# Reworked start of the first layer: two early row tiles normalised from ScalarE sums, and a hand-ordered prologue on all engines

A Trainium2 kernel in raw Bass, reviewed for correctness before it was run.

## The reference

~~~python
import numpy as np
import jax
import jax.numpy as jnp
def _softmax(x, axis=-1):
    return jax.nn.softmax(x, axis=axis)
def _gelu(x):
    return jax.nn.gelu(x, approximate=True)
def _silu(x):
    return jax.nn.silu(x)
def _sigmoid(x):
    return jax.nn.sigmoid(x)
def _layernorm(x, axis=-1, eps=1e-05):
    m = jnp.mean(x, axis=axis, keepdims=True)
    v = jnp.var(x, axis=axis, keepdims=True)
    return (x - m) / jnp.sqrt(v + eps)
def _scatter_add(tgt, idx, src, axis=0):
    return tgt.at[idx].add(src)
def _segment_sum(src, seg, n):
    return jax.ops.segment_sum(src, seg, n)
kernel_name = 'mk_adj_preln_d2_adj_r2_83f32d'
def setup_inputs(seed: int=0):
    np.random.seed(seed)
    _w = jnp.asarray
    def _rec_inputs():
        import jax
        import jax.numpy as jnp
        _gk = jax.random.key(seed)
        x = 0.5 + 0.2887 * jax.random.normal(jax.random.fold_in(_gk, 1), (2048, 512), jnp.float32)
        _a = jax.random.bernoulli(jax.random.fold_in(_gk, 2), 0.000976562, (2048, 2048))
        _a = jnp.logical_or(_a, jnp.eye(2048, dtype=bool))
        _af = _a.astype(jnp.float32)
        _af = _af * jax.random.uniform(jax.random.fold_in(_gk, 3), (2048, 2048), jnp.float32, 0.05, 1)
        adj = _af
        return (x, adj)
    x, adj = _rec_inputs()
    def _L0_gnn_setup():
        import jax, jax.numpy as jnp
        import numpy as np
        NBITS = 4
        N_NODES = 4096
        IN_F = 512
        OUT_F = 512
        def _act_quant(x, alpha, b):
            n = float(2 ** b - 1)
            xd = x / alpha
            xc = jnp.minimum(xd, 1.0)
            xq = jnp.round(xc * n) / n
            return xq * alpha
        def _weight_quant(w, alpha, b):
            n = float(2 ** b - 1)
            wd = w / alpha
            wc = jnp.clip(wd, -1.0, 1.0)
            wq = jnp.round(jnp.abs(wc) * n) / n * jnp.sign(wc)
            return wq * alpha
        key = jax.random.key(seed)
        k1, k2, k3 = jax.random.split(key, 3)
        stdv = 1.0 / np.sqrt(OUT_F)
        inp = {'input': jax.random.uniform(k1, (N_NODES, IN_F), dtype=jnp.float32), 'adj': jax.random.uniform(k2, (N_NODES, N_NODES), dtype=jnp.float32), 'adj_scaling_factor': jnp.float32(2.0), 'weight': jax.random.uniform(k3, (IN_F, OUT_F), minval=-stdv, maxval=stdv, dtype=jnp.float32), 'wgt_alpha': jnp.float32(3.0), 'act_alpha': jnp.float32(1.0), 'act_alpha2': jnp.float32(1.0)}
        return inp
    _L0_gnn_all = _L0_gnn_setup()
    _L0_gnn_in = {k: v for k, v in _L0_gnn_all.items() if k in ('adj_scaling_factor', 'weight', 'wgt_alpha', 'act_alpha', 'act_alpha2')}
    del _L0_gnn_all
    def _L1_gnn_setup():
        import jax, jax.numpy as jnp
        import numpy as np
        N, H, E, HEADS = (1500, 512, 10000, 8)
        DK = H // HEADS
        key = jax.random.key(seed)
        k1, k2, k3, k4 = jax.random.split(key, 4)
        inst_feature = jax.random.normal(k1, (N, H), dtype=jnp.float32)
        rel_pair_index = jax.random.randint(k2, (E, 2), 0, N, dtype=jnp.int64)
        agg = jnp.zeros((N, N), dtype=jnp.float32)
        agg = agg.at[rel_pair_index[:, 0], rel_pair_index[:, 1]].set(1.0)
        agg = agg.at[jnp.arange(N), jnp.arange(N)].set(1.0)
        std = float(np.sqrt(2.0 / (H + DK)))
        Wq = jax.random.normal(k3, (H, H), dtype=jnp.float32) * std
        Wk = jax.random.normal(k4, (H, H), dtype=jnp.float32) * std
        bq = jnp.zeros((H,), dtype=jnp.float32)
        bk = jnp.zeros((H,), dtype=jnp.float32)
        return {'inst_feature': inst_feature, 'aggregator_matrix': agg, 'rel_pair_index': rel_pair_index, 'Wq': Wq, 'bq': bq, 'Wk': Wk, 'bk': bk}
    _L1_gnn_all = _L1_gnn_setup()
    _L1_gnn_in = {k: v for k, v in _L1_gnn_all.items() if k in ('rel_pair_index', 'Wq', 'bq', 'Wk', 'bk')}
    del _L1_gnn_all
    return {'x': x, 'adj': adj, 'L0_gnn_adj_scaling_factor': _L0_gnn_in['adj_scaling_factor'], 'L0_gnn_weight': _L0_gnn_in['weight'], 'L0_gnn_wgt_alpha': _L0_gnn_in['wgt_alpha'], 'L0_gnn_act_alpha': _L0_gnn_in['act_alpha'], 'L0_gnn_act_alpha2': _L0_gnn_in['act_alpha2'], 'L1_gnn_rel_pair_index': _L1_gnn_in['rel_pair_index'], 'L1_gnn_Wq': _L1_gnn_in['Wq'], 'L1_gnn_bq': _L1_gnn_in['bq'], 'L1_gnn_Wk': _L1_gnn_in['Wk'], 'L1_gnn_bk': _L1_gnn_in['bk']}
def reference(x, adj, L0_gnn_adj_scaling_factor, L0_gnn_weight, L0_gnn_wgt_alpha, L0_gnn_act_alpha, L0_gnn_act_alpha2, L1_gnn_rel_pair_index, L1_gnn_Wq, L1_gnn_bq, L1_gnn_Wk, L1_gnn_bk):
    import jax
    import jax.numpy as jnp
    def _L0_gnn_ref(input, adj, adj_scaling_factor, weight, wgt_alpha, act_alpha, act_alpha2):
        import jax, jax.numpy as jnp
        import numpy as np
        NBITS = 4
        N_NODES = 4096
        IN_F = 512
        OUT_F = 512
        def _act_quant(x, alpha, b):
            n = float(2 ** b - 1)
            xd = x / alpha
            xc = jnp.minimum(xd, 1.0)
            xq = jnp.round(xc * n) / n
            return xq * alpha
        def _weight_quant(w, alpha, b):
            n = float(2 ** b - 1)
            wd = w / alpha
            wc = jnp.clip(wd, -1.0, 1.0)
            wq = jnp.round(jnp.abs(wc) * n) / n * jnp.sign(wc)
            return wq * alpha
        bit = NBITS
        wb = bit - 1
        mean = jax.lax.stop_gradient(jnp.mean(weight))
        std = jax.lax.stop_gradient(jnp.std(weight, ddof=1))
        w_norm = (weight - mean) / std
        weight_q = _weight_quant(w_norm, wgt_alpha, wb)
        x = _act_quant(input, act_alpha, bit)
        wgt_delta = wgt_alpha / (2 ** (bit - 1) - 1)
        act_delta = act_alpha / (2 ** bit - 1)
        support = jnp.matmul(x / act_delta, weight_q / wgt_delta)
        support = support * act_delta * wgt_delta
        support = jax.nn.relu(support)
        support_q = _act_quant(support, act_alpha2, bit)
        support_delta = act_alpha2 / (2 ** bit - 1)
        output = jnp.matmul(adj / adj_scaling_factor, support_q / support_delta)
        return output * adj_scaling_factor * support_delta
    def _L1_gnn_ref(inst_feature, aggregator_matrix, rel_pair_index, Wq, bq, Wk, bk):
        import jax, jax.numpy as jnp
        import numpy as np
        N, H, E, HEADS = (1500, 512, 10000, 8)
        DK = H // HEADS
        n = inst_feature.shape[0]
        sub = rel_pair_index[:, 0]
        obj = rel_pair_index[:, 1]
        q = (inst_feature[sub] @ Wq.T + bq).reshape(-1, HEADS, DK)
        k = (inst_feature[obj] @ Wk.T + bk).reshape(-1, HEADS, DK)
        att = ((q * k).sum(-1) / np.sqrt(DK)).T.astype(inst_feature.dtype)
        scores = jnp.zeros((HEADS, n, n), dtype=inst_feature.dtype)
        scores = scores.at[:, sub, obj].set(att)
        mask = (1.0 - aggregator_matrix).astype(bool)
        scores = jnp.where(mask[None], -jnp.inf, scores)
        di = jnp.arange(n)
        scores = scores.at[:, di, di].set(1e-07)
        attn = jax.nn.softmax(scores, axis=2)
        aggregator_factor = attn.sum(axis=0) / HEADS
        return aggregator_factor @ inst_feature
    h = jnp.maximum(_layernorm(x, axis=-1), 0.0)
    x = x + _L0_gnn_ref(h, adj, L0_gnn_adj_scaling_factor, L0_gnn_weight, L0_gnn_wgt_alpha, L0_gnn_act_alpha, L0_gnn_act_alpha2)
    h = jnp.maximum(_layernorm(x, axis=-1), 0.0)
    x = x + _L1_gnn_ref(h, adj, L1_gnn_rel_pair_index, L1_gnn_Wq, L1_gnn_bq, L1_gnn_Wk, L1_gnn_bk)
    return x
_drawn_inputs = setup_inputs
def setup_inputs(seed=0):
    import zlib
    import numpy as np
    out = dict(_drawn_inputs(seed))
    spreads = {'L1_gnn_bq': (0.0, 0.1), 'L1_gnn_bk': (0.0, 0.1)}
    factors = {}
    for name, (base, spread) in spreads.items():
        noise = np.random.default_rng([zlib.crc32(name.encode()), seed]).standard_normal(out[name].shape)
        drawn = base * np.exp(spread * noise) if base else spread * noise
        out[name] = jnp.asarray(drawn.astype(out[name].dtype))
    for name, factor in factors.items():
        out[name] = (out[name] * factor).astype(out[name].dtype)
    return out
~~~

## The kernel before

This version passed the check below.

Parts that the change does not touch are left out, as marked.

~~~python
from contextlib import ExitStack
import concourse.bass as bass
from concourse import mybir
ALU = mybir.AluOpType
ACT = mybir.ActivationFunctionType
AX_X = mybir.AxisListType.X
F32 = mybir.dt.float32
F32R = mybir.dt.float32r
BF16 = mybir.dt.bfloat16
U8 = mybir.dt.uint8
I16 = mybir.dt.int16
I32 = mybir.dt.int32
P = 128
EPS = 1e-5
ACT_LEVELS = 15.0
WGT_LEVELS = 7.0
BELOW_ONE = 1.0 - 2.0**-24
S_SCALE, S_WA, S_AA, S_AA2 = range(4)
C_RSC, C_RWA, C_RAA, C_RAA2, C_QIN, C_SUP0, C_SUP, C_OUT0, C_OUT, C_W = range(10)
W_MEAN, W_D, W_SQ, W_VAR, W_INV, W_ROOT, W_SCALE, W_BIAS = range(8)
def gnn_kernel(nc, x, adj, adj_t, weight, scalars, pairs, wq_t, bq, wk_t, bk, is_pair, out):
    N, D = x.shape
    T = N // P
    KD = D // P
    GT = 4
    G = T // GT
    CHUNK = T * P
    PIECE = CHUNK // 4
    NE = pairs.shape[0]
    EP = next(p for p in range(P, 0, -1) if NE % p == 0)
    EC = NE // EP
    HEADS = 8
    DK = D // HEADS
    LAG = 2
    WARM_SUMS, WARM_FIRST, WARM_T, WARM_S = 14, 14, (12, 4), (0, 12)
    RAW = 7
    PARTS = 3
    RING = 4
    ctx = ExitStack()
    with ctx:
        def sb(name, shape, dt):
            return ctx.enter_context(nc.sbuf_tensor(name, shape, dt))
        def ps(name, shape, dt):
            return ctx.enter_context(nc.psum_tensor(name, shape, dt))
        def align(at):
            return (at + 31) // 32 * 32
        def over(name, shape, dt, at):
            return nc.alloc_sbuf_tensor_at(name, shape, dt, offset=at)
        def sem(name):
            return ctx.enter_context(nc.semaphore(name))
        x_sb = sb("x_sb", [P, T, D], F32)
        sup_at = align(nc.sbuf_base)
        sup = sb("sup", [P, T, D], F32R)
# ... lines 54 to 65 left out
        z_sup = sb("z_sup", [P, 2, D], I16)
        junk = sb("junk", [P, CHUNK], U8)
        ident = sb("ident", [P, P], BF16)
        ones = sb("ones", [P, P], F32)
        sc = sb("sc", [P, 4], F32)
        cn = sb("cn", [P, 10], F32)
        below = sb("below", [P, 1], F32)
        screen = sb("screen", [P, T], F32)
        ones_row = sb("ones_row", [P, 2], F32)
        flag = sb("flag", [P, 1], I32)
        w_st = sb("w_st", [P, KD, 6], F32)
        w_half = sb("w_half", [P, 2], F32)
        w_mv = sb("w_mv", [P, 2], F32)
        w_sm = sb("w_sm", [P, 8], F32)
        x0s = sb("x0s", [P, 2], F32)
        st = sb("st", [P, T + 1, 6], F32)
        mv = sb("mv", [P, T, 2], F32)
        ve = sb("ve", [P, T], F32)
        rv = sb("rv", [P, T], F32)
        rs = sb("rs", [P, T], F32)
        nt = sb("nt", [P, T], F32)
        nm = sb("nm", [P, T], F32)
        row = 4 * N
        kT = over("kT", [P, KD, N], F32, sup_at)
        qT = over("qT", [P, KD, N], F32, parts_at)
        wqT_sb = over("wqT_sb", [P, KD, D], F32, parts_at + 4 * row)
        wkT_sb = over("wkT_sb", [P, KD, D], F32, parts_at + 5 * row)
# ... lines 93 to 108 left out
        psT_i = [acc[4][:, :].bitcast(I16)[:, 0:D], acc[5][:, :].bitcast(I16)[:, 0:D]]
        first_ln = [(0, 1), (1, 1)] + [(t, 2) for t in range(2, T, 2)]
        second_ln = [(0, GT)] + [(t, 1) for t in range(GT, T)]
        FIRST = len(first_ln)
        x_loads = [(0, 1), (1, 1), (2, 2)] + [(g * GT, GT) for g in range(1, G)]
        x_in = [sem(f"x_in{n}") for n in range(len(x_loads))]
        w_in = [sem(f"w_in{k}") for k in range(KD)]
        sc_in = sem("sc_in")
        adj_in = [sem(f"adj_in{b}") for b in range(RAW)]
        const_ready = sem("const_ready")
        ident_zero = sem("ident_zero")
        dve_chain = sem("dve_chain")
        pool_chain = sem("pool_chain")
        w_sum = sem("w_sum")
        w_tot = sem("w_tot")
        w_var = sem("w_var")
        w_sd = sem("w_sd")
        w_scale = sem("w_scale")
        w_bias = sem("w_bias")
        w_rounded = sem("w_rounded")
        wq_ready = sem("wq_ready")
        consts_ready = sem("consts_ready")
        x0_summed = sem("x0_summed")
        x0_squared = sem("x0_squared")
        x0_var = sem("x0_var")
        var_ready = sem("var_ready")
        nm_ready = sem("nm_ready")
        inverse_ready = sem("inverse_ready")
        root_ready = sem("root_ready")
        r_ready = sem("r_ready")
        relu_ready = sem("relu_ready")
        hq_ready = sem("hq_ready")
        hqT_in_psum = sem("hqT_in_psum")
        hqT_ready = sem("hqT_ready")
        sup_in_psum = sem("sup_in_psum")
        z_ready = sem("z_ready")
        sup_ready = sem("sup_ready")
# ... lines 146 to 187 left out
        g_out_stored = sem("g_out_stored")
        def ws(i):
            return w_sm[:, i:i + 1]
        def wait_hi(eng, k):
# ... lines 192 to 206 left out
        last_halves = [(acc[(T - 1) % 8], halves[0]), (acc[(T - 3) % 8], halves[1])]
        def first_no(t):
            return next(n + 1 for n, (a, m) in enumerate(first_ln) if a <= t < a + m)
        def second_no(t):
            return FIRST + next(n + 1 for n, (a, m) in enumerate(second_ln) if a <= t < a + m)
        block = ctx.enter_context(nc.Block())
        def general(eng):
            eng.wait_ge(flag_ready, 1)
            return eng.If(eng.value_load(flag[0:1, 0:1]) > 0)
        def one_ahead(eng, *sems):
            for s, step in sems:
                eng.sem_inc(s, step)
        @block.sync
        def _(sp):
            def load_x(n):
                a, m = x_loads[n]
                sp.dma_start(x_sb[:, a:a + m, :],
                             x[a * P:(a + m) * P, :].rearrange("(t p) d -> p t d", p=P)).then_inc(x_in[n], 16)
            def load_w(k):
                sp.dma_start(w_sb[:, k, :], weight[k * P:(k + 1) * P, :]).then_inc(w_in[k], 16)
            def load_adj(k):
                if k >= RAW:
                    wait_lo(sp, k - RAW)
                    sp.wait_ge(screened, k - RAW + 1)
                sp.dma_start(raw[:, k % RAW, :], adj_t[k]).then_inc(adj_in[k % RAW], 16)
            def store(t):
                for n, cols in enumerate([slice(0, D)] if t < T - 1 else halves):
                    if t < T - 1:
                        sp.wait_ge(out_ready, t + 1)
                    else:
                        sp.wait_ge(last_out_ready, n + 1)
                    sp.dma_start(out[t * P:(t + 1) * P, cols], ring[:, t % RING, cols]).then_inc(out_stored[t % RING], 16)
            load_x(0)
            for k in range(KD):
                load_w(k)
            load_x(1)
            load_x(2)
            load_adj(0)
            load_x(3)
            load_adj(1)
            load_x(4)
            load_adj(2)
            load_x(5)
            for k in range(3, RAW):
                load_adj(k)
            nxt = RAW
            for s in range(GT, T):
                upto = min(T, RAW + 2 * (s - GT + 1))
                while nxt < upto:
                    load_adj(nxt)
                    nxt += 1
                for t in (range(GT) if s == GT else [s - 1]):
                    store(t)
            sp.wait_ge(flag_ready, 1)
# ... lines 261 to 284 left out
        def _(act):
            def split_piece(p):
                k, q = p // 4, p % 4
                if q == 0:
                    act.wait_ge(adj_in[k % RAW], 16 * (k // RAW + 1))
                    wait_part_free(act, k)
                cols = slice(q * PIECE, (q + 1) * PIECE)
                nc.scalar.activation(hi[:, k % PARTS, cols], raw[:, k % RAW, cols], ACT.Copy).then_inc(hi_piece, 1)
            def split_hi(k):
                act.wait_ge(adj_in[k % RAW], 16 * (k // RAW + 1))
                wait_part_free(act, k)
                nc.scalar.activation(hi[:, k % PARTS, :], raw[:, k % RAW, :], ACT.Copy).then_inc(hi_ready, 1)
            def root(n, a, m):
                act.wait_ge(inverse_ready, n)
                nc.scalar.activation(rs[:, a:a + m], rv[:, a:a + m], ACT.Sqrt).then_inc(root_ready, 1)
            def screen_ones(k):
                act.wait_ge(adj_in[k % RAW], 16 * (k // RAW + 1))
                if k:
                    act.wait_ge(screened, k)
                nc.scalar.activation(junk[:, :], raw[:, k % RAW, :], ACT.Relu, bias=below[:, :],
                                     accum_out=screen[:, k:k + 1]).then_inc(screened, 1)
            def relu1(j):
                act.wait_ge(nm_ready, first_no(j))
                if j >= RING:
                    act.wait_ge(hq_ready, j - RING + 1)
                nc.scalar.activation(ring[:, j % RING, :], x_sb[:, j, :], ACT.Relu,
                                     bias=nm[:, j:j + 1]).then_inc(relu_ready, 1)
            def copy_T(j):
                act.wait_ge(hqT_in_psum, j + 1)
                if j >= 2:
                    act.wait_ge(sup_in_psum, j - 1)
                nc.scalar.activation(h_qT[:, j % 2, :], psT_i[j % 2], ACT.Copy).then_inc(hqT_ready, 1)
            def relu_sup(j):
                act.wait_ge(sup_in_psum, j + 1)
                if j >= 2:
                    act.wait_ge(sup_ready, j - 1)
                nc.scalar.activation(z_sup[:, j % 2, :], ps_S[j % 2][:, :], ACT.Relu,
                                     scale=cn[:, C_SUP:C_SUP + 1]).then_inc(z_ready, 1)
            def relu2(t):
                act.wait_ge(nm_ready, second_no(t))
                if t >= RING:
                    act.wait_ge(out_stored[t % RING], 16 * (t // RING))
                nc.scalar.activation(ring[:, t % RING, :], x_sb[:, t, :], ACT.Relu,
                                     bias=nm[:, t:t + 1]).then_inc(yp_ready, 1)
            def round_w(k):
                nc.scalar.activation(w_i[:, k, :], w_sb[:, k, :], ACT.Identity, bias=ws(W_BIAS),
                                     scale=ws(W_SCALE)).then_inc(w_rounded, 1)
            act.dma_start(sc[:, :], scalars.partition_broadcast(P)).then_inc(sc_in, 16)
            act.wait_ge(x_in[0], 16)
            nc.scalar.activation(junk[:, 0:D], x_sb[:, 0, :], ACT.Copy, accum_out=x0s[:, 0:1]).then_inc(x0_summed, 1)
            act.wait_ge(nm_ready, 1)
            nc.scalar.activation(junk[:, 0:D], x_sb[:, 0, :], ACT.Square, bias=nm[:, 0:1],
                                 accum_out=x0s[:, 1:2]).then_inc(x0_squared, 1)
            relu1(0)
            root(1, *first_ln[0])
            act.wait_ge(w_var, 1)
            W = D * D
            nc.scalar.activation(ws(W_ROOT), ws(W_INV), ACT.Sqrt, scale=-(W - 1.0) / W).then_inc(w_sd, 1)
            root(2, *first_ln[1])
            relu1(1)
            act.wait_ge(w_bias, 1)
            round_w(2)
            for j in range(T + LAG):
                if j < T:
                    copy_T(j)
                if j == 0:
                    round_w(3)
                if j % 2 == 0 and j + 2 < T:
                    n = first_no(j + 2)
                    root(n, *first_ln[n - 1])
                if j + 2 < T:
                    relu1(j + 2)
                if 1 <= j <= T:
                    relu_sup(j - 1)
                if j < T - 2:
                    split_piece(j)
                elif j <= T:
                    split_piece(2 * j - T + 2)
                    split_piece(2 * j - T + 3)
                if j == T + 1:
                    split_hi(GT + 1)
            act.wait_ge(const_ready, 3)
            seen = 0
            for s in range(GT, T):
                a, m = second_ln[s - GT]
                if s + 2 < T:
                    split_hi(s + 2)
                upto = min(s + 3, T, 2 * (s - GT + 1))
                if seen < upto:
                    screen_ones(seen)
                    seen += 1
                root(FIRST + 1 + s - GT, a, m)
                for t in range(a, a + m):
                    relu2(t)
# ... lines 379 to 381 left out
            assert seen == T
            root(FIRST + len(second_ln), T - 1, 1)
            with general(act):
                one_ahead(act, (g_qk_ready, 1))
# ... lines 386 to 395 left out
                with act.Fori(0, T) as t:
                    for h in range(HEADS):
                        act.wait_ge(g_max_ready, t * HEADS + (h + 1))
                        nc.scalar.activation(raw[:, 2, :], raw[:, 2, :], ACT.Exp, bias=soft[:, 1:2],
                                             accum_out=soft[:, 2:3]).then_inc(g_exp_ready, 1)
                    act.wait_ge(g_attnT_in_psum, t + 2)
                    act.wait_ge(g_out_in_psum, t + 1)
                    for b in range(KD):
                        ins = nc.scalar.activation(attn_T[:, b * D:(b + 1) * D], acc[b][:, :], ACT.Copy)
                    ins.then_inc(g_attnT_ready, 1)
        @block.gpsimd
        def _(pool):
            nc.gpsimd.memset(ident[:, :], 0.0).then_inc(ident_zero, 1)
            nc.gpsimd.memset(ones[:, :], 1.0).then_inc(const_ready, 1)
            pool.wait_ge(ident_zero, 1)
            nc.gpsimd.affine_select(out=ident[:, :], in_=ident[:, :], compare_op=ALU.not_equal, fill=1.0,
                                    base=0, pattern=[[-1, P]], channel_multiplier=1).then_inc(const_ready, 1)
            nc.gpsimd.memset(below[:, :], -BELOW_ONE).then_inc(const_ready, 1)
            done = [0]
            def chain(ins):
                done[0] += 1
                ins.then_inc(pool_chain, 1)
                pool.wait_ge(pool_chain, done[0])
            def negated_mean(n, a, m):
                pool.wait_ge(var_ready, n - 1)
                nc.gpsimd.tensor_scalar(nm[:, a:a + m], mv[:, a:a + m, 0], -1.0, None, ALU.mult).then_inc(nm_ready, 1)
            def refine(n, a, m, layer):
                r, v, q = rs[:, a:a + m], ve[:, a:a + m], nt[:, a:a + m]
                pool.wait_ge(root_ready, n)
                chain(nc.gpsimd.tensor_tensor(q, r, r, ALU.mult))
                chain(nc.gpsimd.tensor_tensor(q, q, v, ALU.mult))
                chain(nc.gpsimd.tensor_scalar(q, q, -0.5, 1.5, ALU.mult, ALU.add))
                ins = nc.gpsimd.tensor_tensor(r, r, q, ALU.mult)
                if layer == 0:
                    chain(ins)
                    pool.wait_ge(consts_ready, 1)
                    ins = nc.gpsimd.tensor_scalar(r, r, cn[:, C_QIN:C_QIN + 1], None, ALU.mult)
                ins.then_inc(r_ready, 1)
            pool.wait_ge(x0_summed, 1)
            nc.gpsimd.tensor_scalar(nm[:, 0:1], x0s[:, 0:1], -1.0 / D, None, ALU.mult).then_inc(nm_ready, 1)
            pool.wait_ge(x0_squared, 1)
            nc.gpsimd.tensor_scalar(ve[:, 0:1], x0s[:, 1:2], 1.0 / D, EPS, ALU.mult, ALU.add).then_inc(x0_var, 1)
            refine(1, *first_ln[0], 0)
            for n in range(2, FIRST + 1):
                negated_mean(n, *first_ln[n - 1])
                refine(n, *first_ln[n - 1], 0)
            for s in range(GT, T):
                n = FIRST + 1 + s - GT
                negated_mean(n, *second_ln[s - GT])
                refine(n, *second_ln[s - GT], 1)
            with general(pool):
                pool.wait_ge(first_stored, 1)
                nc.gpsimd.memset(raw[:, 0, :], 0.0).then_inc(g_zeroed, 1)
                nc.gpsimd.iota(iota[:, :], pattern=[[1, N]], base=0, channel_multiplier=0,
                               allow_small_or_imprecise_dtypes=True).then_inc(g_iota, 1)
                nc.gpsimd.memset(ident32[:, :], 0.0).then_inc(g_iota, 1)
                nc.gpsimd.iota(row_id[:, :], pattern=[[0, 1]], base=-P, channel_multiplier=1,
                               allow_small_or_imprecise_dtypes=True).then_inc(g_iota, 1)
                pool.wait_ge(g_iota, 3)
                nc.gpsimd.affine_select(out=ident32[:, :], in_=ident32[:, :], compare_op=ALU.not_equal, fill=1.0,
                                        base=0, pattern=[[-1, P]], channel_multiplier=1).then_inc(g_iota, 1)
                pool.wait_ge(g_pairs_zero, 16 * T)
                pool.wait_ge(g_pair_at, 1)
                table = is_pair.rearrange("n (m a) -> (n m) a", a=1)
                for c in range(EC):
                    if c:
                        pool.wait_ge(g_scattered, 16 * c)
                    nc.gpsimd.indirect_dma_start(
                        table, bass.IndirectOffsetOnAxis(ap=pair_at[0:EP, c:c + 1], axis=0), ones[0:EP, 0:1], None,
                    ).then_inc(g_scattered, 16)
        STEPS = 8 + 4 * HEADS - 1
        MASKED = 3e38
        DIAGONAL = 1e-7
        def general_vector(dve):
# ... lines 470 to 474 left out
            for t in range(T):
                dve.wait_ge(g_h2_scaled, t + 1)
                nc.vector.tensor_scalar(h2[:, t, :], h2[:, t, :], 0.0, None, ALU.max).then_inc(g_h2, 1)
            dve.wait_ge(g_h2, T)
            dve.wait_ge(g_pairs_in, 16)
            nc.vector.scalar_tensor_tensor(pair_at[0:EP, :], pair_sb[0:EP, :, 0], float(N), pair_sb[0:EP, :, 1],
                                           ALU.mult, ALU.add).then_inc(g_pair_at, 1)
            dve.wait_ge(g_scattered, 16 * EC)
            with dve.Fori(0, T) as t:
# ... lines 484 to 489 left out
            with dve.Fori(0, T) as t:
# ... lines 491 to 508 left out
                for h in range(HEADS):
# ... lines 510 to 516 left out
                    chain(nc.vector.reduce_max(soft[:, 0:1], raw[:, 2, :], AX_X))
                    nc.vector.tensor_scalar(soft[:, 1:2], soft[:, 0:1], -1.0, None, ALU.mult).then_inc(g_max_ready, 1)
                    dve.wait_ge(g_exp_ready, t * HEADS + (h + 1))
                    chain(nc.vector.reciprocal(soft[:, 3:4], soft[:, 2:3]))
# ... lines 521 to 529 left out
                nc.vector.scalar_tensor_tensor(out_stage, acc[4][:, :], 1.0 / HEADS, x_sb[:, t, :],
                                               ALU.mult, ALU.add).then_inc(g_out_ready, 1)
                assert done[0] == STEPS
        @block.vector
        def _(dve):
            done = [0]
            def step(ins):
                done[0] += 1
                ins.then_inc(dve_chain, 1)
                return done[0]
            def chain(ins):
                dve.wait_ge(dve_chain, step(ins))
            def cc(i):
                return cn[:, i:i + 1]
            def scs(i):
                return sc[:, i:i + 1]
            def constants():
                dve.wait_ge(sc_in, 16)
                chain(nc.vector.reciprocal(cn[:, C_RSC:C_RAA2 + 1], sc[:, :]))
                nc.vector.tensor_scalar(cc(C_QIN), cc(C_RAA), ACT_LEVELS, None, ALU.mult)
                nc.vector.tensor_scalar(cc(C_W), cc(C_RWA), WGT_LEVELS, None, ALU.mult)
                nc.vector.scalar_tensor_tensor(cc(C_SUP0), scs(S_AA), 1.0 / WGT_LEVELS, scs(S_WA), ALU.mult, ALU.mult)
                chain(nc.vector.tensor_tensor(cc(C_OUT0), cc(C_RSC), scs(S_SCALE), ALU.mult))
                nc.vector.tensor_tensor(cc(C_SUP), cc(C_SUP0), cc(C_RAA2), ALU.mult)
                nc.vector.scalar_tensor_tensor(cc(C_OUT), cc(C_OUT0), 1.0 / ACT_LEVELS, scs(S_AA2), ALU.mult,
                                               ALU.mult).then_inc(consts_ready, 1)
            def wait_x(t):
                for n, (a, m) in enumerate(x_loads):
                    if a == t:
                        dve.wait_ge(x_in[n], 16)
            def stats(t):
                return nc.vector.bn_stats(st[:, t, :], x_sb[:, t, :])
            def mean_var(after, a, m):
                dve.wait_ge(dve_chain, after)
                for t in range(a, a + m):
                    ins = nc.vector.bn_aggr(mv[:, t, :], st[:, t, :])
                return step(ins)
            def variance(after, a, m):
                dve.wait_ge(dve_chain, after)
                nc.vector.tensor_scalar(ve[:, a:a + m], mv[:, a:a + m, 1], EPS, None, ALU.add).then_inc(var_ready, 1)
            def inverse(n, a, m):
                dve.wait_ge(var_ready, n - 1)
                nc.vector.reciprocal(rv[:, a:a + m], ve[:, a:a + m]).then_inc(inverse_ready, 1)
            def quantise_h(j):
                dve.wait_ge(relu_ready, j + 1)
                dve.wait_ge(r_ready, first_no(j))
                if j >= 2:
                    dve.wait_ge(hqT_in_psum, j - 1)
                nc.vector.tensor_scalar(h_i[:, j % 2, :], ring[:, j % RING, :], rs[:, j:j + 1], ACT_LEVELS, ALU.mult,
                                        ALU.min).then_inc(hq_ready, 1)
            def quantise_sup(i):
                dve.wait_ge(z_ready, i + 1)
                nc.vector.tensor_scalar(sup[:, i, :], z_sup[:, i % 2, :], ACT_LEVELS, None, ALU.min).then_inc(sup_ready, 1)
            def lo_of_piece(p):
                k, q = p // 4, p % 4
                dve.wait_ge(hi_piece, p + 1)
# ... lines 586 to 592 left out
            def result(t):
                dve.wait_ge(yp_ready, t + 1)
                dve.wait_ge(r_ready, second_no(t))
                nc.vector.scalar_tensor_tensor(ring[:, t % RING, :], ring[:, t % RING, :], rs[:, t:t + 1], x_sb[:, t, :],
                                               ALU.mult, ALU.add).then_inc(out_ready, 1)
            def last_result(t):
                n = FIRST + len(second_ln)
                r, v, q = (z[:, t:t + 1] for z in (rs, ve, nt))
                dve.wait_ge(out_stored[t % RING], 16 * (t // RING))
                relu_at = step(nc.vector.tensor_scalar(ring[:, t % RING, :], x_sb[:, t, :], mv[:, t, 0:1], 0.0,
                                                       ALU.subtract, ALU.max))
                dve.wait_ge(root_ready, n)
                chain(nc.vector.tensor_tensor(q, r, r, ALU.mult))
                chain(nc.vector.scalar_tensor_tensor(q, q, -0.5, v, ALU.mult, ALU.mult))
                chain(nc.vector.scalar_tensor_tensor(r, q, 1.5, r, ALU.add, ALU.mult))
                dve.wait_ge(dve_chain, relu_at)
                for cols in halves:
                    nc.vector.scalar_tensor_tensor(ring[:, t % RING, cols], ring[:, t % RING, cols], r, x_sb[:, t, cols],
                                                   ALU.mult, ALU.add).then_inc(last_out_ready, 1)
            def w_stats(k):
                dve.wait_ge(w_in[k], 16)
                return nc.vector.bn_stats(w_st[:, k, :], w_sb[:, k, :])
            def round_w(k):
                nc.vector.tensor_scalar(w_i[:, k, :], w_sb[:, k, :], ws(W_MEAN), ws(W_SCALE), ALU.subtract,
                                        ALU.mult).then_inc(dve_chain, 1)
                done[0] += 1
                return done[0]
            def clip_w(k):
                nc.vector.tensor_scalar(w_q[:, k, :], w_i[:, k, :], WGT_LEVELS, -WGT_LEVELS, ALU.min,
                                        ALU.max).then_inc(wq_ready, 1)
            constants()
            w_stats(0)
            chain(w_stats(1))
            nc.vector.bn_aggr(w_half[:, :], w_st[:, 0:KD // 2, :].rearrange("p k s -> p (k s)")).then_inc(w_sum, 1)
            w_stats(2)
            dve.wait_ge(x0_var, 1)
            nc.vector.reciprocal(rv[:, 0:1], ve[:, 0:1]).then_inc(inverse_ready, 1)
            after = step(w_stats(3))
            dve.wait_ge(w_tot, 1)
            nc.vector.tensor_scalar(ws(W_MEAN), ps_S[0][:, 0:1], 1.0 / P, None, ALU.mult)
            dve.wait_ge(dve_chain, after)
            chain(nc.vector.bn_aggr(w_mv[:, :], w_st[:, :, :].rearrange("p k s -> p (k s)")))
            chain(nc.vector.tensor_tensor(w_mv[:, 0:1], w_mv[:, 0:1], ws(W_MEAN), ALU.subtract))
            nc.vector.scalar_tensor_tensor(w_mv[:, 1:2], w_mv[:, 0:1], w_mv[:, 0:1], w_mv[:, 1:2], ALU.mult,
                                           ALU.add).then_inc(w_sum, 1)
            wait_x(1)
            stats_at = step(stats(1))
            dve.wait_ge(w_tot, 2)
            chain(nc.vector.tensor_scalar(w_sm[:, W_D:W_SQ + 1], ps_S[1][:, 0:2], 1.0 / P, None, ALU.mult))
            chain(nc.vector.scalar_tensor_tensor(ws(W_VAR), ws(W_D), ws(W_D), ws(W_SQ), ALU.mult, ALU.subtract))
            nc.vector.reciprocal(ws(W_INV), ws(W_VAR)).then_inc(w_var, 1)
            W = D * D
            nc.vector.tensor_tensor(ws(W_MEAN), ws(W_MEAN), ws(W_D), ALU.add)
            nc.vector.tensor_scalar(ws(W_VAR), ws(W_VAR), -W / (W - 1.0), None, ALU.mult)
            variance(mean_var(stats_at, *first_ln[1]), *first_ln[1])
            quantise_h(0)
            dve.wait_ge(w_sd, 1)
            chain(nc.vector.tensor_tensor(ws(W_D), ws(W_ROOT), ws(W_ROOT), ALU.mult))
            nc.vector.tensor_tensor(ws(W_SQ), ws(W_ROOT), cc(C_W), ALU.mult)
            chain(nc.vector.scalar_tensor_tensor(ws(W_D), ws(W_D), -0.5, ws(W_VAR), ALU.mult, ALU.mult))
            nc.vector.scalar_tensor_tensor(ws(W_SCALE), ws(W_D), 1.5, ws(W_SQ), ALU.add, ALU.mult).then_inc(w_scale, 1)
            inverse(2, *first_ln[1])
            dve.wait_ge(w_scale, 1)
            nc.vector.scalar_tensor_tensor(ws(W_BIAS), ws(W_SCALE), -1.0, ws(W_MEAN), ALU.mult, ALU.mult).then_inc(w_bias, 1)
            rounded = [round_w(k) for k in range(KD // 2)]
            for k in range(KD // 2):
                dve.wait_ge(dve_chain, rounded[k])
                clip_w(k)
            wait_x(2)
            stats(2)
            after = step(stats(3))
            for k in range(KD // 2, KD):
                dve.wait_ge(w_rounded, k - KD // 2 + 1)
                clip_w(k)
            variance(mean_var(after, *first_ln[2]), *first_ln[2])
            inverse(3, *first_ln[2])
            nxt = 4
            for j in range(T + 2):
                if j + 1 < T:
                    quantise_h(j + 1)
                if 1 <= j <= T:
                    lo_of_piece(j - 1)
                if nxt < T:
                    wait_x(nxt)
                    ins = stats(nxt)
                    if nxt % 2:
                        n = first_no(nxt)
                        variance(mean_var(step(ins), *first_ln[n - 1]), *first_ln[n - 1])
                        inverse(n, *first_ln[n - 1])
                    nxt += 1
                if 1 <= j <= T:
                    quantise_sup(j - 1)
                if j == T:
                    lo_of_piece(T)
                    lo_of_piece(T + 1)
                if j == T + 1:
                    lo_of_piece(T + 2)
                    lo_of_piece(T + 3)
                    split_lo(GT + 1)
            for s in range(GT, T + 1):
                a, m = second_ln[s - GT]
                sources = ([(t, acc[t % 8], slice(0, D)) for t in range(a, a + m)] if s < T else
                           [(a, bank, cols) for bank, cols in last_halves])
                for n, (t, bank, cols) in enumerate(sources):
                    dve.wait_ge(acc_done, a + n + 1)
                    nc.vector.scalar_tensor_tensor(x_sb[:, t, cols], bank[:, cols], cc(C_OUT), x_sb[:, t, cols],
                                                   ALU.mult, ALU.add).then_inc(x1_ready, 1)
                    if s == T:
                        dve.wait_ge(x1_ready, a + n + 1)
                        ins = nc.vector.bn_stats(st[:, a + n, :], x_sb[:, t, cols])
                if s < T:
                    for t in range(a, a + m):
                        dve.wait_ge(x1_ready, t + 1)
                        ins = stats(t)
                    after = mean_var(step(ins), a, m)
                else:
                    dve.wait_ge(dve_chain, step(ins))
                    after = step(nc.vector.bn_aggr(mv[:, a, :], st[:, a:a + 2, :].rearrange("p h s -> p (h s)")))
                variance(after, a, m)
# ... lines 712 to 719 left out
                if s + 2 == T:
                    dve.wait_ge(screened, T)
                    chain(nc.vector.reduce_sum(ones_row[:, 0:1], screen[:, 0:T], AX_X))
                    nc.vector.tensor_scalar(ones_row[:, 1:2], ones_row[:, 0:1], 0.0, None, ALU.is_gt).then_inc(row_counted, 1)
                if s + 1 == T:
                    dve.wait_ge(flag_sum, 1)
# ... lines 726 to 729 left out
        def _(pe):
            def transposes(j):
# ... lines 732 to 737 left out
                ins.then_inc(hqT_in_psum, 1)
            def support(j):
                pe.wait_ge(hqT_ready, j + 1)
                if j == 0:
# ... lines 742 to 750 left out
            def part(ring_of, slot, at):
                return ring_of[:, slot, at * P:(at + 1) * P]
            def aggregate_first(j):
                k = j // GT
                pe.wait_ge(sup_ready, j + 1)
# ... lines 756 to 765 left out
            def aggregate(t):
# ... lines 767 to 769 left out
                if t >= 8:
                    pe.wait_ge(x1_ready, t - 8 + 1)
                for bank, cols in [(acc[t % 8], slice(0, D))] if t < T - 1 else last_halves:
                    if t == T - 1 and cols is halves[1]:
                        pe.wait_ge(x1_ready, T - 2)
# ... lines 775 to 778 left out
                                               start=False, stop=(j == T - 1))
                    ins.then_inc(acc_done, 1)
            pe.wait_ge(const_ready, 2)
            def warm_up(count):
                for _ in range(count):
                    nc.tensor.matmul(acc[0][:, 0:P], ident[:, :], ident[:, :], start=True, stop=True)
            pe.wait_ge(w_sum, 1)
            nc.tensor.matmul(ps_S[0][:, 0:1], ones[:, :], w_half[:, 0:1], start=True, stop=True).then_inc(w_tot, 1)
            warm_up(WARM_SUMS)
            pe.wait_ge(w_sum, 2)
            nc.tensor.matmul(ps_S[1][:, 0:2], ones[:, :], w_mv[:, :], start=True, stop=True).then_inc(w_tot, 1)
            warm_up(WARM_FIRST)
            for j in range(T + LAG):
                if j < T:
                    transposes(j)
                if j < LAG:
                    warm_up(WARM_T[j])
                if 1 <= j <= T:
                    support(j - 1)
                if j < LAG:
                    warm_up(WARM_S[j])
                if j >= LAG:
                    aggregate_first(j - LAG)
            for t in range(GT, T):
                if t == T - 1:
                    pe.wait_ge(row_counted, 1)
                    pe.wait_ge(x1_ready, 9)
                    nc.tensor.matmul(acc[0][:, 0:1], ones[:, :], ones_row[:, 1:2], start=True, stop=True).then_inc(flag_sum, 1)
                aggregate(t)
            with general(pe):
                one_ahead(pe, (g_projected, 1), (g_scores, 1), (g_attnT_in_psum, 1), (g_out_in_psum, 1))
                pe.wait_ge(first_stored, 1)
                pe.wait_ge(g_iota, 4)
                pe.wait_ge(g_weights_in, 64)
                pe.wait_ge(g_h2, T)
# ... lines 814 to 849 left out
def kernel(x, adj, L0_gnn_adj_scaling_factor, L0_gnn_weight, L0_gnn_wgt_alpha, L0_gnn_act_alpha, L0_gnn_act_alpha2,
# ... lines 851 to 855 left out
    N, D = x.shape
    T, GT = N // P, 4
# ... lines 858 to 874 left out
    args = [nc.dram_tensor(n, a.shape, mybir.dt.from_np(a.dtype), kind="ExternalInput").ap() for n, a in arrays.items()]
    out = nc.dram_tensor("out", x.shape, F32, kind="ExternalOutput").ap()
    is_pair = nc.dram_tensor("is_pair", (N, N), F32, kind="Internal").ap()
# ... lines 878 to 881 left out
~~~

## The change

The change shortens the start of the kernel. Row tile 0 is loaded from the ScalarE queue while the weights load on the other queue, a throwaway `Sqrt` of a column of ones touches the function early, and the first two row tiles both get their mean and variance from ScalarE sums instead of `bn_stats`. The first trips of the software pipeline are written out by hand on ScalarE, VectorE, GpSimd and TensorE, so that quantising, transposing, the support product and the aggregation of early tiles start sooner. The steady loops then run from trip 3 or 4.

~~~diff
--- before.py
+++ after.py
@@ -30,10 +30,10 @@
     EP = next(p for p in range(P, 0, -1) if NE % p == 0)
     EC = NE // EP
     HEADS = 8
     DK = D // HEADS
-    LAG = 2
-    WARM_SUMS, WARM_FIRST, WARM_T, WARM_S = 14, 14, (12, 4), (0, 12)
+    EARLY = 2
+    WARM_SUMS, WARM_FIRST, WARM_T = 16, 12, (24, 12)
     RAW = 7
     PARTS = 3
     RING = 4
     ctx = ExitStack()
@@ -76,9 +76,10 @@
         w_st = sb("w_st", [P, KD, 6], F32)
         w_half = sb("w_half", [P, 2], F32)
         w_mv = sb("w_mv", [P, 2], F32)
         w_sm = sb("w_sm", [P, 8], F32)
-        x0s = sb("x0s", [P, 2], F32)
+        xs = sb("xs", [P, EARLY, 2], F32)
+        root_of_one = sb("root_of_one", [P, 1], F32)
         st = sb("st", [P, T + 1, 6], F32)
         mv = sb("mv", [P, T, 2], F32)
         ve = sb("ve", [P, T], F32)
         rv = sb("rv", [P, T], F32)
@@ -127,11 +128,12 @@
         w_bias = sem("w_bias")
         w_rounded = sem("w_rounded")
         wq_ready = sem("wq_ready")
         consts_ready = sem("consts_ready")
-        x0_summed = sem("x0_summed")
-        x0_squared = sem("x0_squared")
-        x0_var = sem("x0_var")
+        table_ready = sem("table_ready")
+        x_summed = sem("x_summed")
+        x_squared = sem("x_squared")
+        x_var = sem("x_var")
         var_ready = sem("var_ready")
         nm_ready = sem("nm_ready")
         inverse_ready = sem("inverse_ready")
         root_ready = sem("root_ready")
@@ -235,9 +237,8 @@
                         sp.wait_ge(out_ready, t + 1)
                     else:
                         sp.wait_ge(last_out_ready, n + 1)
                     sp.dma_start(out[t * P:(t + 1) * P, cols], ring[:, t % RING, cols]).then_inc(out_stored[t % RING], 16)
-            load_x(0)
             for k in range(KD):
                 load_w(k)
             load_x(1)
             load_x(2)
@@ -328,35 +329,59 @@
                                      bias=nm[:, t:t + 1]).then_inc(yp_ready, 1)
             def round_w(k):
                 nc.scalar.activation(w_i[:, k, :], w_sb[:, k, :], ACT.Identity, bias=ws(W_BIAS),
                                      scale=ws(W_SCALE)).then_inc(w_rounded, 1)
+            def sums(t):
+                act.wait_ge(x_in[t], 16)
+                if t:
+                    act.wait_ge(x_squared, t)
+                nc.scalar.activation(junk[:, 0:D], x_sb[:, t, :], ACT.Copy, accum_out=xs[:, t, 0:1]).then_inc(x_summed, 1)
+                act.wait_ge(nm_ready, t + 1)
+                nc.scalar.activation(junk[:, 0:D], x_sb[:, t, :], ACT.Square, bias=nm[:, t:t + 1],
+                                     accum_out=xs[:, t, 1:2]).then_inc(x_squared, 1)
+            act.dma_start(x_sb[:, 0, :], x[0:P, :]).then_inc(x_in[0], 16)
             act.dma_start(sc[:, :], scalars.partition_broadcast(P)).then_inc(sc_in, 16)
-            act.wait_ge(x_in[0], 16)
-            nc.scalar.activation(junk[:, 0:D], x_sb[:, 0, :], ACT.Copy, accum_out=x0s[:, 0:1]).then_inc(x0_summed, 1)
-            act.wait_ge(nm_ready, 1)
-            nc.scalar.activation(junk[:, 0:D], x_sb[:, 0, :], ACT.Square, bias=nm[:, 0:1],
-                                 accum_out=x0s[:, 1:2]).then_inc(x0_squared, 1)
+            act.wait_ge(const_ready, 1)
+            nc.scalar.activation(root_of_one[:, :], ones[:, 0:1], ACT.Sqrt).then_inc(table_ready, 1)
+            sums(0)
             relu1(0)
             root(1, *first_ln[0])
+            sums(1)
             act.wait_ge(w_var, 1)
             W = D * D
             nc.scalar.activation(ws(W_ROOT), ws(W_INV), ACT.Sqrt, scale=-(W - 1.0) / W).then_inc(w_sd, 1)
+            relu1(1)
             root(2, *first_ln[1])
-            relu1(1)
+            copy_T(0)
             act.wait_ge(w_bias, 1)
             round_w(2)
-            for j in range(T + LAG):
+            round_w(3)
+            split_piece(0)
+            relu_sup(0)
+            copy_T(1)
+            root(3, *first_ln[2])
+            relu1(2)
+            split_piece(1)
+            relu_sup(1)
+            relu1(3)
+            copy_T(2)
+            copy_T(3)
+            root(4, *first_ln[3])
+            split_piece(2)
+            relu1(4)
+            relu1(5)
+            relu_sup(2)
+            split_piece(3)
+            for j in range(4, T + 2):
+                if j <= T:
+                    relu_sup(j - 1)
                 if j < T:
                     copy_T(j)
-                if j == 0:
-                    round_w(3)
                 if j % 2 == 0 and j + 2 < T:
                     n = first_no(j + 2)
                     root(n, *first_ln[n - 1])
                 if j + 2 < T:
                     relu1(j + 2)
-                if 1 <= j <= T:
-                    relu_sup(j - 1)
                 if j < T - 2:
                     split_piece(j)
                 elif j <= T:
                     split_piece(2 * j - T + 2)
@@ -416,34 +441,43 @@
                 done[0] += 1
                 ins.then_inc(pool_chain, 1)
                 pool.wait_ge(pool_chain, done[0])
             def negated_mean(n, a, m):
-                pool.wait_ge(var_ready, n - 1)
+                pool.wait_ge(var_ready, n - EARLY)
                 nc.gpsimd.tensor_scalar(nm[:, a:a + m], mv[:, a:a + m, 0], -1.0, None, ALU.mult).then_inc(nm_ready, 1)
-            def refine(n, a, m, layer):
+            def refine(n, a, m):
                 r, v, q = rs[:, a:a + m], ve[:, a:a + m], nt[:, a:a + m]
                 pool.wait_ge(root_ready, n)
                 chain(nc.gpsimd.tensor_tensor(q, r, r, ALU.mult))
                 chain(nc.gpsimd.tensor_tensor(q, q, v, ALU.mult))
                 chain(nc.gpsimd.tensor_scalar(q, q, -0.5, 1.5, ALU.mult, ALU.add))
-                ins = nc.gpsimd.tensor_tensor(r, r, q, ALU.mult)
-                if layer == 0:
-                    chain(ins)
-                    pool.wait_ge(consts_ready, 1)
-                    ins = nc.gpsimd.tensor_scalar(r, r, cn[:, C_QIN:C_QIN + 1], None, ALU.mult)
-                ins.then_inc(r_ready, 1)
-            pool.wait_ge(x0_summed, 1)
-            nc.gpsimd.tensor_scalar(nm[:, 0:1], x0s[:, 0:1], -1.0 / D, None, ALU.mult).then_inc(nm_ready, 1)
-            pool.wait_ge(x0_squared, 1)
-            nc.gpsimd.tensor_scalar(ve[:, 0:1], x0s[:, 1:2], 1.0 / D, EPS, ALU.mult, ALU.add).then_inc(x0_var, 1)
-            refine(1, *first_ln[0], 0)
-            for n in range(2, FIRST + 1):
+                return nc.gpsimd.tensor_tensor(r, r, q, ALU.mult)
+            def scale_r(a, m):
+                r = rs[:, a:a + m]
+                pool.wait_ge(consts_ready, 1)
+                nc.gpsimd.tensor_scalar(r, r, cn[:, C_QIN:C_QIN + 1], None, ALU.mult).then_inc(r_ready, 1)
+            def mean_of_sum(t):
+                pool.wait_ge(x_summed, t + 1)
+                nc.gpsimd.tensor_scalar(nm[:, t:t + 1], xs[:, t, 0:1], -1.0 / D, None, ALU.mult).then_inc(nm_ready, 1)
+            def var_of_squares(t):
+                pool.wait_ge(x_squared, t + 1)
+                nc.gpsimd.tensor_scalar(ve[:, t:t + 1], xs[:, t, 1:2], 1.0 / D, EPS, ALU.mult, ALU.add).then_inc(x_var, 1)
+            mean_of_sum(0)
+            var_of_squares(0)
+            chain(refine(1, *first_ln[0]))
+            mean_of_sum(1)
+            scale_r(*first_ln[0])
+            var_of_squares(1)
+            chain(refine(2, *first_ln[1]))
+            scale_r(*first_ln[1])
+            for n in range(3, FIRST + 1):
                 negated_mean(n, *first_ln[n - 1])
-                refine(n, *first_ln[n - 1], 0)
+                chain(refine(n, *first_ln[n - 1]))
+                scale_r(*first_ln[n - 1])
             for s in range(GT, T):
                 n = FIRST + 1 + s - GT
                 negated_mean(n, *second_ln[s - GT])
-                refine(n, *second_ln[s - GT], 1)
+                refine(n, *second_ln[s - GT]).then_inc(r_ready, 1)
             with general(pool):
                 pool.wait_ge(first_stored, 1)
                 nc.gpsimd.memset(raw[:, 0, :], 0.0).then_inc(g_zeroed, 1)
                 nc.gpsimd.iota(iota[:, :], pattern=[[1, N]], base=0, channel_multiplier=0,
@@ -567,10 +601,16 @@
             def variance(after, a, m):
                 dve.wait_ge(dve_chain, after)
                 nc.vector.tensor_scalar(ve[:, a:a + m], mv[:, a:a + m, 1], EPS, None, ALU.add).then_inc(var_ready, 1)
             def inverse(n, a, m):
-                dve.wait_ge(var_ready, n - 1)
+                if n <= EARLY:
+                    dve.wait_ge(x_var, n)
+                else:
+                    dve.wait_ge(var_ready, n - EARLY)
                 nc.vector.reciprocal(rv[:, a:a + m], ve[:, a:a + m]).then_inc(inverse_ready, 1)
+            def normalise(n, last):
+                variance(mean_var(step(last), *first_ln[n - 1]), *first_ln[n - 1])
+                inverse(n, *first_ln[n - 1])
             def quantise_h(j):
                 dve.wait_ge(relu_ready, j + 1)
                 dve.wait_ge(r_ready, first_no(j))
                 if j >= 2:
@@ -619,34 +659,31 @@
                 return done[0]
             def clip_w(k):
                 nc.vector.tensor_scalar(w_q[:, k, :], w_i[:, k, :], WGT_LEVELS, -WGT_LEVELS, ALU.min,
                                         ALU.max).then_inc(wq_ready, 1)
-            constants()
             w_stats(0)
             chain(w_stats(1))
             nc.vector.bn_aggr(w_half[:, :], w_st[:, 0:KD // 2, :].rearrange("p k s -> p (k s)")).then_inc(w_sum, 1)
             w_stats(2)
-            dve.wait_ge(x0_var, 1)
-            nc.vector.reciprocal(rv[:, 0:1], ve[:, 0:1]).then_inc(inverse_ready, 1)
+            inverse(1, *first_ln[0])
             after = step(w_stats(3))
             dve.wait_ge(w_tot, 1)
             nc.vector.tensor_scalar(ws(W_MEAN), ps_S[0][:, 0:1], 1.0 / P, None, ALU.mult)
             dve.wait_ge(dve_chain, after)
             chain(nc.vector.bn_aggr(w_mv[:, :], w_st[:, :, :].rearrange("p k s -> p (k s)")))
             chain(nc.vector.tensor_tensor(w_mv[:, 0:1], w_mv[:, 0:1], ws(W_MEAN), ALU.subtract))
             nc.vector.scalar_tensor_tensor(w_mv[:, 1:2], w_mv[:, 0:1], w_mv[:, 0:1], w_mv[:, 1:2], ALU.mult,
                                            ALU.add).then_inc(w_sum, 1)
-            wait_x(1)
-            stats_at = step(stats(1))
+            constants()
             dve.wait_ge(w_tot, 2)
             chain(nc.vector.tensor_scalar(w_sm[:, W_D:W_SQ + 1], ps_S[1][:, 0:2], 1.0 / P, None, ALU.mult))
             chain(nc.vector.scalar_tensor_tensor(ws(W_VAR), ws(W_D), ws(W_D), ws(W_SQ), ALU.mult, ALU.subtract))
             nc.vector.reciprocal(ws(W_INV), ws(W_VAR)).then_inc(w_var, 1)
             W = D * D
-            nc.vector.tensor_tensor(ws(W_MEAN), ws(W_MEAN), ws(W_D), ALU.add)
-            nc.vector.tensor_scalar(ws(W_VAR), ws(W_VAR), -W / (W - 1.0), None, ALU.mult)
-            variance(mean_var(stats_at, *first_ln[1]), *first_ln[1])
+            step(nc.vector.tensor_tensor(ws(W_MEAN), ws(W_MEAN), ws(W_D), ALU.add))
+            after = step(nc.vector.tensor_scalar(ws(W_VAR), ws(W_VAR), -W / (W - 1.0), None, ALU.mult))
             quantise_h(0)
+            dve.wait_ge(dve_chain, after)
             dve.wait_ge(w_sd, 1)
             chain(nc.vector.tensor_tensor(ws(W_D), ws(W_ROOT), ws(W_ROOT), ALU.mult))
             nc.vector.tensor_tensor(ws(W_SQ), ws(W_ROOT), cc(C_W), ALU.mult)
             chain(nc.vector.scalar_tensor_tensor(ws(W_D), ws(W_D), -0.5, ws(W_VAR), ALU.mult, ALU.mult))
@@ -659,29 +696,36 @@
                 dve.wait_ge(dve_chain, rounded[k])
                 clip_w(k)
             wait_x(2)
             stats(2)
-            after = step(stats(3))
             for k in range(KD // 2, KD):
                 dve.wait_ge(w_rounded, k - KD // 2 + 1)
                 clip_w(k)
-            variance(mean_var(after, *first_ln[2]), *first_ln[2])
-            inverse(3, *first_ln[2])
-            nxt = 4
-            for j in range(T + 2):
+            quantise_h(1)
+            normalise(3, stats(3))
+            lo_of_piece(0)
+            quantise_sup(0)
+            wait_x(4)
+            stats(4)
+            lo_of_piece(1)
+            quantise_sup(1)
+            quantise_h(2)
+            normalise(4, stats(5))
+            quantise_h(3)
+            nxt = 6
+            for j in range(3, T + 2):
                 if j + 1 < T:
                     quantise_h(j + 1)
-                if 1 <= j <= T:
+                if j <= T:
                     lo_of_piece(j - 1)
-                if nxt < T:
-                    wait_x(nxt)
-                    ins = stats(nxt)
-                    if nxt % 2:
-                        n = first_no(nxt)
-                        variance(mean_var(step(ins), *first_ln[n - 1]), *first_ln[n - 1])
-                        inverse(n, *first_ln[n - 1])
-                    nxt += 1
-                if 1 <= j <= T:
+                for _ in range(2 if j == 3 else 1):
+                    if nxt < T:
+                        wait_x(nxt)
+                        ins = stats(nxt)
+                        if nxt % 2:
+                            normalise(first_no(nxt), ins)
+                        nxt += 1
+                if j <= T:
                     quantise_sup(j - 1)
                 if j == T:
                     lo_of_piece(T)
                     lo_of_piece(T + 1)
@@ -787,19 +831,23 @@
             warm_up(WARM_SUMS)
             pe.wait_ge(w_sum, 2)
             nc.tensor.matmul(ps_S[1][:, 0:2], ones[:, :], w_mv[:, :], start=True, stop=True).then_inc(w_tot, 1)
             warm_up(WARM_FIRST)
-            for j in range(T + LAG):
+            for j in range(EARLY):
+                transposes(j)
+                warm_up(WARM_T[j])
+                support(j)
+            aggregate_first(0)
+            transposes(2)
+            transposes(3)
+            aggregate_first(1)
+            support(2)
+            for j in range(4, T + 2):
+                if j <= T:
+                    support(j - 1)
                 if j < T:
                     transposes(j)
-                if j < LAG:
-                    warm_up(WARM_T[j])
-                if 1 <= j <= T:
-                    support(j - 1)
-                if j < LAG:
-                    warm_up(WARM_S[j])
-                if j >= LAG:
-                    aggregate_first(j - LAG)
+                aggregate_first(j - 2)
             for t in range(GT, T):
                 if t == T - 1:
                     pe.wait_ge(row_counted, 1)
                     pe.wait_ge(x1_ready, 9)
~~~

## The check

The check is the build for the chip, then a run in the instruction-level simulator with its race detector on. The run must end, and the outputs must be finite and agree with the reference within bounds. The ways it can end:

A. it passes
B. a data race: two accesses to the same memory (SBUF, PSUM or DRAM) that nothing orders, a PSUM bank conflict among them
C. a semaphore race: a wait that different increments can meet, or an increment or clear that is not ordered with a wait and can change what the wait sees
D. deadlock or hang: instructions wait on each other for ever, whether the build finds the cycle, the simulator stops, or the run times out
E. NaN or inf turns up in an output or on the way
F. wrong values: finite, but they differ from the reference by more than the check allows
G. a read of memory that was never written or still holds another tile's data, or an access out of bounds
H. the build refuses the kernel: no space, an operand or instruction that the hardware rules do not allow, or a check of the builder such as low-precision accumulation
I. the chip stops the program with an error

## The review, before the run

**Semaphore offsets.** `var_ready` loses one increment because tile 1 now goes through `x_var`.
- Groups 3 to 9 give 7 increments and the 13 second-layer groups give 13, so 20 in all.
- `negated_mean` and `inverse` both wait for `n - EARLY`. Group 3 waits for 1, group 10 for 8, and the last group, 22, would wait for 20. These match.
- `nm_ready`, `r_ready` and `x_var` are raised only by GpSimd, `inverse_ready` only by VectorE and `root_ready` only by ScalarE, each in order of n. No wait can be met by a wrong increment.
- `act.wait_ge(const_ready, 1)` is met by the memset of `ones`. All three increments are GpSimd's in program order, and TensorE's wait for 2 already relied on that order.
- `x_in[0]` is raised only by the new ScalarE DMA, because `load_x(0)` is gone from `sp`.

**Coverage of the hand-written trips.**
- ScalarE: `copy_T` 0–3 then 4–15; `relu1` 0–5 then 6–15; `relu_sup` 0–2 then 3–15; `split_piece` 0–3, 4–13, then pairs 14–19; `root` 1–4 then 5–9.
- VectorE: `quantise_h` 0–3 then 4–15; `lo_of_piece` and `quantise_sup` 0–1 then from 2; `stats` 2–5, then 6 and 7 in trip 3, then one a trip up to 15.
- TensorE: transposes 0–3 then 4–15; support 0–2 then 3–15; `aggregate_first` 0–1 then 2–15.
- Nothing is skipped or repeated.

**Deadlock, prologue.**
- `sums(1)` waits for `nm_ready` 2, which needs only `refine(1)`, and `root(1)` is issued before it.
- `quantise_h(0)` needs `r_ready` 1, so `consts_ready`. `constants()` now sits before it on VectorE and waits only for `sc_in`.
- `copy_T(0)` stands before `round_w(2)`. It needs transposes(0), which needs `hq_ready` 1 and no weights.
- support(0) needs the clipped weights. `round_w(3)` precedes `relu_sup(0)` on ScalarE, so no cycle forms.
- `copy_T(3)` needs `hq_ready` 4. `quantise_h(3)` needs `relu1(3)`, earlier on ScalarE, and `hqT_in_psum` 2.
- `relu_sup(2)` needs support(2), which follows `aggregate_first(1)` and so needs `sup_ready` 2. All of that is issued earlier.

**Deadlock, steady state.** TensorE trip j needs only trip j-1 of the others. ScalarE trip j needs TensorE trip j and VectorE up to j-1. VectorE trip j needs ScalarE trip j for `z_ready`. `root(5)` at ScalarE trip 4 uses `normalise(5)` from VectorE trip 3. There is no cycle.

**Reused buffers.**
- `h_i`, `h_qT`, `z_sup` and `ring` keep their explicit waits.
- `psT_i` is safe even if the unseen body of `transposes` has no wait. transposes(3) follows support(1), which waited for `hqT_ready` 2; transposes(4) follows support(3), which waited for 4.
- `ps_S` is safe likewise, since support(3) follows `aggregate_first(1)` and `sup_ready` 2 implies the second `relu_sup` is done.
- `warm_up` writes `acc[0]` only before `aggregate_first(0)`.
- `junk` is guarded by the `nm_ready` wait inside `sums` and by `x_squared` between the two calls.

**VectorE read after write.** The removed `variance(mean_var(...))` used to fence `W_MEAN` and `W_VAR`. The new `step` on each and `dve.wait_ge(dve_chain, after)` replace it. `C_W` is covered by the later chain inside `constants()`. GpSimd's read of `ve[:, 1:2]` is ordered through `x_var`, `inverse_ready` and `root_ready`.

**Tile 1 without `wait_x(1)`.** VectorE no longer reads it early. ScalarE waits for `x_in[1]`, and the later VectorE update is ordered behind that through `acc_done`.

**Space and numerics.** The new tensors add a few bytes per partition, and there is one more semaphore. Tile 1's variance is a centred sum of squares, the method tile 0 already used; a rare rounding flip is possible but small.

**Least trust.** The unshown VectorE lines after the second-layer `variance(after, a, m)`: a literal `var_ready` count there would now be one too high and hang. The visible helpers suggest that `inverse` is used.

Chances: A 0.88, B 0.03, C 0.02, D 0.03, E 0.005, F 0.02, G 0.005, H 0.01, I 0.

Forecast: A

## The result

The version passed the check. It also gave the right result on a Trainium2 chip.

## An earlier try

An earlier version of this change failed with a data race:

~~~text
RaceCondition: Single-core race (core 0)
WRITE(w_sm) without proper synchronization with prior op READ(w_sm) which is DVE instruction #21, but this WRITE is only synchronized with DVE instructions through #20.
Prior Instruction I-1282 : DVE TensorTensor out=[dt.float32@w_sm_set:[[8, 128], [1, 1]]] in=[dt.float32@w_sm_set:[[8, 128], [1, 1]], dt.float32@w_sm_set+1:[[8, 128], [1, 1]]] op=AluOpType.add 
Current Instruction I-1288 : DVE TensorTensor wait:S[w_sd]>=1 out=[dt.float32@w_sm_set+1:[[8, 128], [1, 1]]] in=[dt.float32@w_sm_set+5:[[8, 128], [1, 1]], dt.float32@w_sm_set+5:[[8, 128], [1, 1]]] op=AluOpType.mult  update:S[dve_chain]++1
~~~

From that version to this one:

~~~diff
--- before.py
+++ after.py
@@ -673,21 +673,22 @@
             chain(nc.vector.tensor_tensor(w_mv[:, 0:1], w_mv[:, 0:1], ws(W_MEAN), ALU.subtract))
             nc.vector.scalar_tensor_tensor(w_mv[:, 1:2], w_mv[:, 0:1], w_mv[:, 0:1], w_mv[:, 1:2], ALU.mult,
                                            ALU.add).then_inc(w_sum, 1)
             constants()
             dve.wait_ge(w_tot, 2)
             chain(nc.vector.tensor_scalar(w_sm[:, W_D:W_SQ + 1], ps_S[1][:, 0:2], 1.0 / P, None, ALU.mult))
             chain(nc.vector.scalar_tensor_tensor(ws(W_VAR), ws(W_D), ws(W_D), ws(W_SQ), ALU.mult, ALU.subtract))
             nc.vector.reciprocal(ws(W_INV), ws(W_VAR)).then_inc(w_var, 1)
             W = D * D
-            nc.vector.tensor_tensor(ws(W_MEAN), ws(W_MEAN), ws(W_D), ALU.add)
-            nc.vector.tensor_scalar(ws(W_VAR), ws(W_VAR), -W / (W - 1.0), None, ALU.mult)
+            step(nc.vector.tensor_tensor(ws(W_MEAN), ws(W_MEAN), ws(W_D), ALU.add))
+            after = step(nc.vector.tensor_scalar(ws(W_VAR), ws(W_VAR), -W / (W - 1.0), None, ALU.mult))
             quantise_h(0)
+            dve.wait_ge(dve_chain, after)
             dve.wait_ge(w_sd, 1)
             chain(nc.vector.tensor_tensor(ws(W_D), ws(W_ROOT), ws(W_ROOT), ALU.mult))
             nc.vector.tensor_tensor(ws(W_SQ), ws(W_ROOT), cc(C_W), ALU.mult)
             chain(nc.vector.scalar_tensor_tensor(ws(W_D), ws(W_D), -0.5, ws(W_VAR), ALU.mult, ALU.mult))
             nc.vector.scalar_tensor_tensor(ws(W_SCALE), ws(W_D), 1.5, ws(W_SQ), ALU.add, ALU.mult).then_inc(w_scale, 1)
             inverse(2, *first_ln[1])
             dve.wait_ge(w_scale, 1)
             nc.vector.scalar_tensor_tensor(ws(W_BIAS), ws(W_SCALE), -1.0, ws(W_MEAN), ALU.mult, ALU.mult).then_inc(w_bias, 1)
             rounded = [round_w(k) for k in range(KD // 2)]
~~~

## Why

The version passed the check and gave the right result on a Trainium2 chip. The earlier try shows one place where the change had first failed.

**The weight statistics on VectorE.** The old `variance(mean_var(stats_at, *first_ln[1]), *first_ln[1])` had a second job. Its `bn_aggr` came after the two updates of `W_MEAN` and `W_VAR`, and `variance` waited for that `bn_aggr` on `dve_chain`. Moving tile 1 to ScalarE sums removed the block and that wait with it.

In the earlier try the add `ws(W_MEAN) + ws(W_D)` read `W_D` as DVE instruction #21. The later `ws(W_ROOT) * ws(W_ROOT)` wrote `W_D` and waited only for `w_sd`. Counting VectorE instructions from `w_stats(0)`, the reciprocal that raises `w_var` is number 20 and the add is number 21.

The path `w_var`, ScalarE `Sqrt`, `w_sd` therefore covers VectorE only through 20, as the report says. `quantise_h(0)` lies between the two, but its waits do not cover the add either.

The final version gives both updates a `step` and adds `dve.wait_ge(dve_chain, after)`. The count cannot reach `after` until both increments have arrived, so the write to `W_D` follows the add's read. That is the whole difference between the two versions, and it decides the case.

**Counts of `var_ready`.** Tile 1 now raises `x_var`. Groups 3 to 9 give seven increments of `var_ready` and thirteen second-layer groups follow, so group n is increment n - 2. Both `negated_mean` and, for n above `EARLY`, `inverse` use `n - EARLY`.

With the old `n - 1`, VectorE in `normalise(3, stats(3))` would wait for a second increment. In code order that increment comes later, from `normalise(4, stats(5))` on the same engine, so VectorE would wait for itself. Not run.

**`root(1)` before `sums(1)`.** ScalarE issues `root(1, *first_ln[0])` first. `sums(1)` then waits for `nm_ready` 2, which GpSimd raises in `mean_of_sum(1)`, after `refine(1)`, which waits for `root_ready` 1. With the two ScalarE calls swapped, `sums(1)` would stand ahead of the root it depends on, a deadlock. Not run.

**`constants()` before `quantise_h(0)`.** VectorE's `quantise_h(0)` waits for `r_ready` 1. GpSimd raises it in `scale_r`, after waiting for `consts_ready`. `constants()` was moved down on VectorE but still comes before `quantise_h(0)`, so the wait can be met. Placed after it, VectorE would wait for its own later work. Not run.

**`junk` and the sums.** The second `sums` call waits for `x_squared`, so its first write to `junk` follows the earlier `Square`. Inside one call, the wait for `nm_ready` at t + 1 puts the `Square` after the `Copy`, through GpSimd's read of the sum.

**Coverage.** Each of `copy_T`, `relu1`, `relu_sup`, `quantise_h`, `quantise_sup`, transposes, support and `aggregate_first` runs once for every j from 0 to 15 across the prologue and the loop. The second `stats` in trip j = 3 makes up the lead: tiles 6 and 7 there, then one a trip.

**What is not settled.** `tensor_scalar` overwrites `W_VAR` soon after the reciprocal reads it, with no wait between, and that pair passed before and after. No run shows which rule of the detector separates it from the reported pair. No run shows either whether the `step` on the add was needed; in the old version a counted instruction placed after both updates was enough.

## On a chip

The version also gave the right result on a Trainium2 chip. What these runs leave open is whether the order holds at other timings, and whether small differences in the ScalarE `Sqrt` near a rounding step could move a quantised value. The Trainium skill's "ScalarE: Activation LUTs" page gives `Sqrt` a loose error budget, and the code refines each root that it uses on GpSimd or VectorE; nothing shown measures how close any value lies to a step.

## The review in hindsight

The forecast was right. The step that decided it was the paragraph "VectorE read after write", which saw that the removed block "used to fence `W_MEAN` and `W_VAR`" and that the new `step` calls and `dve.wait_ge(dve_chain, after)` replace it. The earlier try failed at exactly that place, so this was the right thing to look for.

The flaw is in the naming. The reported hazard is a write after a read, on `W_D`: the add reads it and `ws(W_ROOT) * ws(W_ROOT)` overwrites it. The review named only the two results and only the read-after-write direction. Listing the operands that the two updates read, and then the next write to each, would have shown `W_D` before any run. The added wait covers it, so the conclusion stands.

The counts of `var_ready`, the order of `root(1)` and `sums(1)`, and the place of `constants()` were worked out correctly and closed those deadlock suspicions with code; the one about unshown VectorE lines stayed open until the run.

## What to carry to other kernels

When a block of work is removed or moved to another engine, list the waits inside it and ask which neighbouring instructions relied on them, although those instructions have nothing to do with the block's own data. Check overwrites of operands as well as reads of results. A wait that comes back through another engine covers at most the instructions up to the one whose increment started that path; one issued just after it is not covered.
